# Two cross-attention layers, soft mixture of experts and gated feed-forward block

A Trainium2 kernel in Tile, and a series of changes to it. Each change is traced through the code, then its result is given.

The kernel keeps all tokens in `x_sb` and runs layer-0 attention in one Python-unrolled loop of 8 * B + 12 = 76 steps, followed by the expert stage, a second attention layer and a feed-forward block. In each step `scores` issues, where the index lies from 0 to 63, the query-major products for index h and the key-major products for index h - 6; in every fourth step `pair_maxima` and, for index h - 10, `values` follow, before and after the functions registered for the step in `whole`. `keys0` and `values0` return closures that are kept in `halves` for the following step, and `values` returns a `turn_back` closure in the same way. The helpers `matmul` and `transpose` keep the Tensor instructions issued through them in program order, while most Vector and Scalar work may move ahead when it is ready. PSUM is split into two "big" tiles, three "mm" tiles and one "o" tile, and a tile waits at its first write until a slot of its tag is released.

## The inputs

The reference program's inputs, by name, type and shape:

~~~text
x: float32 [8, 256, 256]
ctx_768: float32 [8, 256, 192]
mask_BxS2_bf1: bool [8, 256]
L0_xattn_Wq: float32 [256, 256]
L0_xattn_Wk: float32 [192, 256]
L0_xattn_Wv: float32 [192, 256]
L0_xattn_Wo: float32 [256, 256]
L0_ffn_norm_gamma: float32 [256]
L0_ffn_slot_norm_gamma: float32 [256]
L0_ffn_slot_embeds: float32 [8, 128, 256]
L0_ffn_w1: float32 [8, 256, 1024]
L0_ffn_b1: float32 [8, 1024]
L0_ffn_w2: float32 [8, 1024, 256]
L0_ffn_b2: float32 [8, 256]
L1_xattn_w_q: float32 [256, 1024]
L1_xattn_w_k: float32 [192, 1024]
L1_xattn_w_v: float32 [192, 1024]
L1_xattn_w_out: float32 [1024, 256]
L1_xattn_b_out: float32 [256]
L1_ffn_W_r: float32 [256, 256]
L1_ffn_W_k: float32 [256, 256]
L1_ffn_W_v: float32 [256, 256]
L1_ffn_mu_r: float32 [256]
L1_ffn_mu_k: float32 [256]
~~~

## The kernel

This version passes the check below. Parts that the changes do not touch are left out, as marked.

~~~python
from contextlib import ExitStack
import concourse.bass as bass
import concourse.tile as tile
from concourse import mybir
from concourse.masks import make_identity
from concourse._compat import with_exitstack
F32 = mybir.dt.float32
U8 = mybir.dt.uint8
AF = mybir.ActivationFunctionType
ALU = mybir.AluOpType
AX = mybir.AxisListType
P = 128
B, S, D, C = 8, 256, 256, 192
NT = B * S // P
H = 16
HD0, HD1 = 16, 64
DA = H * HD1
E, SL, HID = 8, 128, 1024
BIG = float(2.0**100)
EPS = 1e-5
def run_grouped(steps, background, pieces, order, size=2):
    background = list(background)
    groups = [steps[i : i + size] for i in range(0, len(steps), size)]
    depth = max(len(s) for s in steps)
    for n in range(len(groups) + depth - 1):
        for k in order:
            if k is None:
                for piece in background[:pieces]:
                    piece()
                background = background[pieces:]
            elif 0 <= n - k < len(groups):
                for step in groups[n - k]:
                    if k < len(step) and step[k] is not None:
                        step[k]()
# ... lines 35 to 50 left out
def kernel_body(ctx: ExitStack, tc: tile.TileContext, a: dict, out: bass.AP):
    nc = tc.nc
    const = ctx.enter_context(tc.tile_pool(name="const", bufs=1))
    stat = ctx.enter_context(tc.tile_pool(name="stat", bufs=2))
    work = ctx.enter_context(tc.tile_pool(name="work", bufs=2))
    ps = ctx.enter_context(tc.tile_pool(name="ps", bufs=1, space=bass.MemoryType.PSUM))
    def matmul(out, lhsT, rhs, start, stop):
        tc.keep_in_program_order(nc.tensor.matmul(out, lhsT=lhsT, rhs=rhs, start=start, stop=stop))
    def transpose(out, in_):
        tc.keep_in_program_order(nc.tensor.transpose(out, in_, ident))
    def free_transpose(out, in_):
        nc.tensor.transpose(out, in_, ident)
    def ps_big(name):
        return ps.tile([P, 1024], F32, tag="big", bufs=2, name=name)
    def ps_mm(name):
        return ps.tile([P, 512], F32, tag="mm", bufs=3, name=name)
    def ps_o(name):
        return ps.tile([P, 512], F32, tag="o", bufs=1, name=name)
    moe_stats = {}
    x_sb = const.tile([P, NT, D], F32, name="x_sb")
    ctx0T = const.tile([P, B * S], F32, name="ctx0T")
    ctx1T = const.tile([P, B * S], F32, name="ctx1T")
    ident = const.tile([P, P], F32, name="ident")
    gam = const.tile([P, 2], F32, name="gam")
    sgam = const.tile([P, 2], F32, name="sgam")
    b1 = const.tile([P, E, HID // P], F32, name="b1")
    anyk = const.tile([P, B], F32, name="anyk")
    epsb = const.tile([P, 1], F32, name="epsb")
    make_identity(nc, ident)
    nc.gpsimd.memset(epsb, EPS)
    def load_x(p):
        nc.sync.dma_start(
            x_sb[:, 4 * p : 4 * p + 4, :],
            a["x"][512 * p : 512 * (p + 1), :].rearrange("(t p) d -> p t d", p=P),
        )
    def ln_half(half, name):
        mv = stat.tile([P, 8, 2], F32, tag="mv", name=f"mv_{name}")
        for i in range(8):
            st = stat.tile([P, 6], F32, tag="bst", bufs=4, name=f"bst_{name}_{i}")
            nc.vector.bn_stats(st, x_sb[:, half * 8 + i, :])
            nc.vector.bn_aggr(mv[:, i, :], st)
        rstd = stat.tile([P, 8], F32, tag="rstd", name=f"rstd_{name}")
        nc.scalar.activation(rstd, mv[:, :, 1], AF.Sqrt, bias=epsb)
        nc.vector.reciprocal(rstd, rstd)
        return mv, rstd
    def ln_pair(p, name):
        mv = stat.tile([P, 4, 2], F32, tag="mvp", bufs=4, name=f"mvp_{name}")
        for i in range(4):
            st = stat.tile([P, 6], F32, tag="bst", bufs=4, name=f"bst_{name}_{i}")
            nc.vector.bn_stats(st, x_sb[:, 4 * p + i, :])
            nc.vector.bn_aggr(mv[:, i, :], st)
        rstd = stat.tile([P, 4], F32, tag="rstdp", bufs=4, name=f"rstdp_{name}")
        nc.scalar.activation(rstd, mv[:, :, 1], AF.Sqrt, bias=epsb)
        nc.vector.reciprocal(rstd, rstd)
        return mv, rstd
    def moe_mean(g):
        mv = stat.tile([P, 4, 2], F32, tag="mvp", bufs=4, name=f"mvp_moe_{g}")
        for i in range(4):
            st = stat.tile([P, 6], F32, tag="bst", bufs=4, name=f"bst_moe_{g}_{i}")
            nc.vector.bn_stats(st, x_sb[:, 4 * g + i, :])
            nc.vector.bn_aggr(mv[:, i, :], st)
        moe_stats[g] = mv
    def moe_scale(groups):
        got = []
        for g in groups:
            mv = moe_stats[g]
            roots = stat.tile([P, 2, 4], F32, tag="roots", bufs=3, name=f"roots_{g}")
            for i, (bias, scale) in enumerate(((epsb, 1.0), (0.0, float(D)))):
                tc.keep_in_program_order(
                    nc.scalar.activation(
                        roots[:, i, :], mv[:, :, 1], AF.Sqrt, bias=bias, scale=scale
                    )
                )
            got.append((g, mv, roots))
        for g, mv, roots in got:
            scl = stat.tile([P, 4], F32, tag="scl", bufs=3, name=f"scl_{g}")
            rstd = stat.tile([P, 4], F32, tag="rstdm", bufs=3, name=f"rstdm_{g}")
            nc.vector.reciprocal(rstd, roots[:, 0, :])
            nc.vector.tensor_tensor(scl, roots[:, 1, :], rstd, ALU.mult)
            nc.vector.tensor_scalar(scl, scl, 1e-12, None, ALU.max)
            nc.vector.reciprocal(scl, scl)
            nc.vector.scalar_tensor_tensor(scl, scl, 16.0, rstd, ALU.mult, ALU.mult)
            moe_stats[g] = mv, scl
    def normed(b, mv, scl, name, of=8):
        xh = work.tile([P, 2, D], F32, tag="xh", bufs=3, name=f"xh_{name}_{b}")
        for t in range(2):
            i = (2 * b + t) % of
            nc.vector.tensor_scalar(
                xh[:, t, :],
                x_sb[:, 2 * b + t, :],
                mv[:, i, 0:1],
                scl[:, i : i + 1],
                ALU.subtract,
# ... lines 144 to 146 left out
    def transposed(xh, name, turn=None):
        pt = ps_mm(f"pt_{name}")
        for c in range(2):
            for t in range(2):
                (turn or free_transpose)(
                    pt[:, c * 256 + t * P : c * 256 + (t + 1) * P],
                    xh[:, t, c * P : (c + 1) * P])
        return pt.rearrange("p (c n) -> p c n", c=2)
    moe_pool = ExitStack()
    snT = moe_pool.enter_context(tc.tile_pool(name="snp", bufs=1)).tile(
        [P, 2, E * SL], F32, name="snT"
    )
    pr = moe_pool.enter_context(tc.tile_pool(name="pr", bufs=1, side="right"))
    def moe_tiles(pool, i):
        return dict(
            CT=pool.tile([P, 2, E, S], F32, name=f"CT_{i}"),
            slots=[pool.tile([P, 512], F32, name=f"slots_{i}_{e}") for e in range(E)],
            w1=pool.tile([P, 2, HID], F32, name=f"w1_{i}"),
            w2=pool.tile([P, HID // P, D], F32, name=f"w2_{i}"),
            b2=pool.tile([P, D], F32, name=f"b2_{i}"),
        )
    def load_expert(to, e):
        nc.sync.dma_start(to["w1"], a["w1"][e].rearrange("(c p) f -> p c f", p=P))
        nc.sync.dma_start(to["w2"], a["w2"][e].rearrange("(c p) f -> p c f", p=P))
        nc.sync.dma_start(to["b2"], a["b2"][e].partition_broadcast(P))
    moe_sets = [moe_tiles(pr, 0)]
    with ExitStack() as l0:
        w0 = l0.enter_context(tc.tile_pool(name="w0", bufs=1))
        p0 = l0.enter_context(tc.tile_pool(name="p0", bufs=2))
        def load_ctx(p):
            cols = slice(512 * p, 512 * (p + 1))
            nc.sync.dma_start(ctx0T[:, cols], a["ctxT"][0:P, cols])
            for h in range(2):
                nc.sync.dma_start(ctx1T[64 * h : 64 * h + 64, cols], a["ctxT"][P:C, cols])
        wk = w0.tile([P, 2, 512], F32, name="wk")
# ... lines 182 to 186 left out
        maskb = w0.tile([P, B * S], U8, name="maskb")
        nc.scalar.dma_start(maskb, a["mask"].partition_broadcast(P))
        cq = w0.tile([P, 1], F32, name="cq")
        nc.scalar.dma_start(cq, a["cq"])
        wq = w0.tile([P, 2, 512], F32, name="wq")
        nc.scalar.dma_start(wq, a["wq0"].rearrange("(c p) f -> p c f", p=P))
        wv = w0.tile([P, 2, D], F32, name="wv")
# ... lines 194 to 200 left out
        wo = w0.tile([P, 2, D], F32, name="wo")
# ... lines 202 to 207 left out
        se = w0.tile([P, E, D], F32, name="se")
# ... lines 209 to 215 left out
        krows = w0.tile([P, B * S], F32, name="krows")
        kscale = stat.tile([P, B], F32, tag="kscale", bufs=1, name="kscale")
        kshift = stat.tile([P, B], F32, tag="kshift", bufs=1, name="kshift")
        ones = stat.tile([P, 1], F32, tag="kones", bufs=1, name="kones")
# ... lines 220 to 222 left out
        def key_rows(p):
            for b in (2 * p, 2 * p + 1):
                nc.vector.tensor_scalar(
                    krows[:, S * b : S * (b + 1)],
                    maskb[:, S * b : S * (b + 1)],
                    kscale[:, b : b + 1],
                    kshift[:, b : b + 1],
                    ALU.mult,
                    ALU.add,
                )
        key_rows(0)
        qscale = stat.tile([P, B], F32, tag="qscale", bufs=1, name="qscale")
        nc.vector.tensor_scalar(qscale, anyk, HD0**-0.5, None, ALU.mult)
        ssq = stat.tile([P, E], F32, tag="ssq", bufs=1, name="ssq")
        def slot_sum(e):
            sq = work.tile([P, 2, D], F32, tag="xh", bufs=3, name=f"sq_{e}")
            nc.vector.tensor_tensor(sq[:, 0, :], se[:, e, :], se[:, e, :], ALU.mult)
            nc.vector.tensor_reduce(ssq[:, e : e + 1], sq[:, 0, :], AX.X, ALU.add)
        def slot_scale():
            nc.scalar.activation(ssq, ssq, AF.Sqrt)
            nc.vector.tensor_scalar(ssq, ssq, 1e-12, None, ALU.max)
            nc.vector.reciprocal(ssq, ssq)
            nc.vector.tensor_scalar(ssq, ssq, 16.0, None, ALU.mult)
        def slot_piece(e2):
            sn = work.tile([P, 2, D], F32, tag="xh", bufs=3, name=f"sn_{e2}")
            for t in range(2):
                e = 2 * e2 + t
                nc.vector.tensor_scalar(
                    sn[:, t, :], se[:, e, :], ssq[:, e : e + 1], None, ALU.mult
                )
            pt = transposed(sn, f"sn_{e2}", transpose)
            for c in range(2):
                nc.vector.tensor_scalar(
                    snT[:, c, e2 * 256 : (e2 + 1) * 256],
                    pt[:, c, :],
                    sgam[:, c : c + 1],
                    None,
                    ALU.mult,
                )
        Vs = [w0.tile([P, 2, H, 32], F32, name=f"V0_{i}") for i in range(2)]
# ... lines 263 to 265 left out
        NMs = [w0.tile([P, 2, 4, P], F32, name=f"NM0_{i}") for i in range(2)]
        for m in NMs:
            nc.gpsimd.memset(m, 0.0)
        tos = []
        def keys0(p, t2):
            if t2 == 0:
                KT = p0.tile([P, 4, 512], F32, tag="KT", bufs=2, name=f"KT0_{p}")
                tos[2 * p]["KT"] = tos[2 * p + 1]["KT"] = KT
            KT = tos[2 * p]["KT"]
            tok = slice(512 * p, 512 * (p + 1))
            pk = [ps_mm(f"k0_{p}_{t2}_{h}") for h in range(2)]
            cols = [slice((2 * t2 + h) * P, (2 * t2 + h + 1) * P) for h in range(2)]
            for h in range(2):
                matmul(
                    pk[h], lhsT=wk[:, 0, cols[h]], rhs=ctx0T[:, tok], start=True, stop=False
                )
            def halves():
                for h in range(2):
                    r = slice(64 * h, 64 * h + 64)
                    matmul(
                        pk[h], lhsT=wk[r, 1, cols[h]], rhs=ctx1T[r, tok], start=False, stop=True
                    )
                for h in range(2):
                    tc.keep_in_program_order(
                        nc.vector.tensor_tensor(
                            KT[:, 2 * t2 + h, :], pk[h], krows[:, tok], ALU.add
                        )
                    )
            return halves
        def values0(b):
            V = tos[b]["V"] = Vs[b % 2]
            pv = [ps_mm(f"v0_{b}_{h}") for h in range(2)]
            tok = [slice(S * b + h * P, S * b + (h + 1) * P) for h in range(2)]
            for h in range(2):
                matmul(
                    pv[h][:, :D], lhsT=ctx0T[:, tok[h]], rhs=wv[:, 0, :], start=True, stop=False
                )
            def halves():
                for h in range(2):
                    r = slice(64 * h, 64 * h + 64)
                    matmul(
                        pv[h][:, :D],
                        lhsT=ctx1T[r, tok[h]],
                        rhs=wv[r, 1, :],
                        start=False,
                        stop=True,
                    )
                for h in range(2):
                    nc.scalar.copy(
                        V[:, h, :, 0:HD0], pv[h][:, :D].rearrange("p (h d) -> p h d", h=H)
                    )
            return halves
        def tokens0(b):
            xT = tos[b]["xT"] = p0.tile([P, 2, S], F32, tag="xT", bufs=2, name=f"xT0_{b}")
            mv, rstd = stats0[b // 2]
            pt = transposed(normed(b, mv, rstd, "l0", of=4), f"x0_{b}", transpose)
            nc.scalar.copy(xT, pt)
        def queries0(b, t2):
            if t2 == 0:
                tos[b]["QT"] = p0.tile([P, 4, S], F32, tag="QT", bufs=3, name=f"QT0_{b}")
            pq = ps_mm(f"q0_{b}_{t2}").rearrange("p (t n) -> p t n", t=2)
            for i in range(2):
                t = 2 * t2 + i
                for c in range(2):
                    matmul(
                        pq[:, i, :],
                        lhsT=wq[:, c, t * P : (t + 1) * P],
                        rhs=tos[b]["xT"][:, c, :],
                        start=(c == 0),
                        stop=(c == 1),
                    )
            nc.scalar.activation(
                tos[b]["QT"][:, 2 * t2 : 2 * t2 + 2, :],
                pq,
                AF.Identity,
                bias=cq,
                scale=qscale[:, b : b + 1],
            )
        def scores(q, k):
# ... lines 345 to 349 left out
            if k:
                b, t, kc = k
                for j in range(4):
                    r = slice(32 * j, 32 * j + HD0 + 2)
                    matmul(
                        sc[j // 2][:, j % 2, 1, :],
                        lhsT=tos[b]["KT"][r, t, b % 2 * S + kc * P : b % 2 * S + (kc + 1) * P],
                        rhs=tos[b]["QT"][r, t, :],
                        start=True,
                        stop=True,
                    )
            if q:
                b, t, qb = q
                for j in range(4):
                    r = slice(32 * j, 32 * j + HD0 + 1)
                    matmul(
                        sc[j // 2][:, j % 2, 0, :],
                        lhsT=tos[b]["QT"][r, t, qb * P : (qb + 1) * P],
                        rhs=tos[b]["KT"][r, t, b % 2 * S : (b % 2 + 1) * S],
                        start=True,
                        stop=True,
                    )
            if k:
                ex = p0.tile([P, 4, S], F32, tag="ex", bufs=6, name="ex_" + "_".join(map(str, k)))
                tos[k[0]][f"ex{k[1]}{k[2]}"] = ex
            for i in range(2):
                if q:
                    nc.vector.tensor_reduce(
                        NMs[(2 * b + t // 2) % 2][
                            :, qb, t, HD0 + 1 + 64 * i : 64 * i + 64 : 32
                        ],
                        sc[i][:, :, 0, :],
# ... lines 382 to 385 left out
                if k:
                    tc.keep_in_program_order(
                        nc.scalar.activation(
                            ex[:, 2 - 2 * i : 4 - 2 * i, :], sc[1 - i][:, :, 1, :], AF.Exp
                        )
                    )
        def pair_maxima(b, t2, to):
            pt = ps_mm(f"nm_{b}_{t2}").rearrange("p (t q) -> p t q", t=2)
            nm = NMs[(2 * b + t2) % 2]
            for i in range(2):
                for qb in range(2):
                    transpose(pt[:, i, qb * P : (qb + 1) * P], nm[:, qb, 2 * t2 + i, :])
            qt = to["QT"][:, 2 * t2 : 2 * t2 + 2, :]
            tc.keep_in_program_order(nc.vector.tensor_tensor(qt, pt, qt, ALU.add))
        def values(b, t2, to):
            po = ps_o(f"o_{b}_{t2}").rearrange("p (t q) -> p t q", t=2)
# ... lines 402 to 412 left out
            if t2 == 0:
                to["ot"] = p0.tile([P, 2, S], F32, tag="ot", bufs=2, name=f"ot_{b}")
            zt = p0.tile([P, 2, 8, 32], F32, tag="zt", bufs=1, name=f"zt_{b}_{t2}")
            zs = p0.tile([P, 8, 2, HD0], F32, tag="zs", bufs=2, name=f"zs_{b}_{t2}")
            rz = stat.tile([P, 2, 8], F32, tag="rz0", bufs=2, name=f"rz_{b}_{t2}")
# ... lines 418 to 427 left out
            def turn_back():
                tc.keep_in_program_order(
                    nc.vector.transpose(to["ot"][:, t2, :], zs.rearrange("p s i d -> p (s i d)"))
                )
            return turn_back
        def project(b, qb, to):
            if qb == 0:
                to["po"] = ps_mm(f"po_{b}").rearrange("p (q d) -> p q d", q=2)
            for t in range(2):
                matmul(
                    to["po"][:, qb, :],
                    lhsT=to["ot"][:, t, qb * P : (qb + 1) * P],
                    rhs=wo[:, t, :],
                    start=(t == 0),
                    stop=(t == 1),
                )
            if qb == 1:
                nc.vector.tensor_tensor(
                    x_sb[:, 2 * b : 2 * b + 2, :],
                    to["po"],
                    x_sb[:, 2 * b : 2 * b + 2, :],
                    ALU.add,
                )
        whole = {}
        def at(h, f):
            whole.setdefault(h, []).append(f)
        stats0 = [ln_pair(0, "l0_0")]
        tos += [{} for b in range(B)]
        keys0(0, 0)()
        tokens0(0)
        queries0(0, 0)
        at(0, lambda: keys0(0, 1))
        at(1, lambda: queries0(0, 1))
        at(1, lambda: tokens0(1))
        at(2, lambda: values0(0))
        at(3, lambda: queries0(1, 0))
        at(5, lambda: queries0(1, 1))
        at(9, lambda: values0(1))
        for p in range(1, 4):
            h, b = 16 * (p - 1), 2 * p
            for f, k in zip(
                (lambda b=b: tokens0(b), lambda b=b: queries0(b, 0), lambda b=b: queries0(b, 1)),
                (0, 5, 7) if h else (5, 6, 7),
            ):
                at(h + k, f)
            at(h + 2, lambda p=p: key_rows(p))
            at(h + 4, lambda p=p: keys0(p, 0))
            at(h + 8, lambda b=b: tokens0(b + 1))
            at(h + 12, lambda p=p: keys0(p, 1))
            at(h + 13, lambda b=b: queries0(b + 1, 0))
            at(h + 15, lambda b=b: queries0(b + 1, 1))
            at(h + 17, lambda b=b: values0(b))
            at(h + 25, lambda b=b: values0(b + 1))
        stats0 += [ln_pair(p, f"l0_{p}") for p in range(1, 4)]
        for e in range(E):
            at(1 + e // 2, lambda e=e: slot_sum(e))
        at(5, slot_scale)
        for g in range(3):
            at(16 * g + 28, lambda g=g: moe_mean(g))
        at(30, lambda: moe_scale([0]))
        at(63, lambda: moe_scale([1, 2]))
        for e2 in range(4):
            at(17 + 8 * e2, lambda e2=e2: slot_piece(e2))
        for b in range(B):
            for qb in range(2):
                at(8 * b + 19, lambda b=b, qb=qb: project(b, qb, tos[b]))
        lgs = [[se[:, 4 * t + 2 * m : 4 * t + 2 * m + 2, :] for m in range(2)] for t in range(2)]
        lgs = [[v.rearrange("p e d -> p (e d)") for v in u] for u in lgs]
        ems = [krows[:, 0:1024], krows[:, 1024:2048], wk.rearrange("p c f -> p (c f)")]
        dt = wq
        set0 = moe_sets[0]
        rzn0 = stat.tile([P, 4], F32, tag="rzn", bufs=2, name="rzn_0")
        turn_of_em = [0]
        def next_em():
            turn_of_em[0] += 1
            return ems[turn_of_em[0] % 3]
        def routing0(b):
            st = {}
            def prepare():
                mv, scl = moe_stats[0]
                st["xh"] = normed(b, mv, scl, "moe", of=4)
                pt = transposed(st["xh"], f"xm_{b}", transpose)
                st["xnT"] = p0.tile([P, 2, S], F32, tag="xT", bufs=2, name=f"xnT_{b}")
                for c in range(2):
                    nc.vector.tensor_scalar(
                        st["xnT"][:, c, :], pt[:, c, :], gam[:, c : c + 1], None, ALU.mult
                    )
            def by_token(t, m):
                if m == 0:
                    st["nm"] = stat.tile([P, 4], F32, tag="nm", bufs=4, name=f"nmn_{b}_{t}")
# ... lines 518 to 529 left out
                if m == 1:
                    nc.vector.tensor_tensor(nm[:, 2:3], nm[:, 0:1], nm[:, 1:2], ALU.min)
                    en = st[f"en{t}"] = next_em()
                    z = stat.tile([P, 4], F32, tag="zm", bufs=4, name=f"zn_{b}_{t}")
                    for i in range(2):
                        nc.scalar.activation(
                            en[:, i * 512 : (i + 1) * 512],
                            lgs[t][i],
                            AF.Exp,
                            bias=nm[:, 2:3],
                            accum_out=z[:, i : i + 1],
                        )
                    nc.vector.tensor_tensor(z[:, 2:3], z[:, 0:1], z[:, 1:2], ALU.add)
                    nc.vector.reciprocal(rzn0[:, 2 * b + t : 2 * b + t + 1], z[:, 2:3])
            def turn_token(t):
                for m in range(2):
                    pt = ps_mm(f"ptn_{b}_{t}_{m}")
                    for i in range(4):
                        e = 4 * m + i
                        transpose(
                            pt[:, i * P : (i + 1) * P], st[f"en{t}"][:, e * P : (e + 1) * P]
                        )
                    nc.vector.tensor_copy(
                        set0["CT"][:, b, 4 * m : 4 * m + 4, t * P : (t + 1) * P],
                        pt.rearrange("p (e n) -> p e n", e=4),
                    )
            def by_slot(q):
                es = st[f"es{q}"] = next_em().rearrange("p (i n) -> p i n", i=4)
                nm = stat.tile([P, 4], F32, tag="nm", bufs=4, name=f"nms_{b}_{q}")
                z = stat.tile([P, 4], F32, tag="zm", bufs=4, name=f"zs_{b}_{q}")
                for h in range(2):
# ... lines 561 to 570 left out
                    for i in range(2):
                        k = 2 * h + i
                        nc.scalar.activation(
                            es[:, k, :],
                            pl[:, i, :],
                            AF.Exp,
                            bias=nm[:, k : k + 1],
                            accum_out=z[:, k : k + 1],
                        )
# ... lines 580 to 583 left out
            def turn_slot(q):
                for t in range(2):
                    pt = ps_mm(f"pts_{b}_{q}_{t}")
                    for i in range(4):
                        transpose(
                            pt[:, i * P : (i + 1) * P],
                            st[f"es{q}"][:, i, t * P : (t + 1) * P],
                        )
                    nc.scalar.copy(dt[:, t, :], pt)
# ... lines 593 to 607 left out
                        None,
                        ALU.mult,
                    )
            return prepare, by_token, turn_token, by_slot, turn_slot, fill
        for b, plan in enumerate(
            (
                "P47 T48.00 T49.01 U51.0 T52.10 T53.11 S54.0 U55.1 S55.1 D56.0 F57.00 F57.01 "
                "D58.1 F60.10 F61.11",
                "P59 T63.00 T64.01 T65.10 U66.0 T68.11 S68.0 U69.1 S69.1 D70.0 F71.00 F72.01 "
                "D73.1 F74.10 F75.11",
            )
        ):
            does = dict(zip("PTUSDF", routing0(b)))
            for step in plan.split():
                when, _, args = step[1:].partition(".")
                at(int(when), lambda f=does[step[0]], args=args: f(*map(int, args)))
        at(50, lambda: load_expert(set0, 0))
        turn_back, halves = None, []
        for h in range(8 * B + 12):
            q, k = [
                (i // 8, i % 8 // 2, i % 2) if 0 <= i < 8 * B else None for i in (h, h - 6)
            ]
            if q or k:
                scores(q, k)
            if turn_back:
# ... lines 633 to 637 left out
            if k % 4 == 0 and 0 <= k < 8 * B:
                pair_maxima(k // 8, k % 8 // 4, tos[k // 8])
            halves = [g for g in [f() for f in whole.get(h, ())] if g]
            k = h - 10
            if k % 4 == 0 and 0 <= k < 8 * B:
                turn_back = values(k // 8, k % 8 // 4, tos[k // 8])
    xat_stats = {}
    with ExitStack() as l0f:
        pm = l0f.enter_context(tc.tile_pool(name="pm", bufs=2))
        moe_sets.append(moe_tiles(l0f.enter_context(tc.tile_pool(name="po", bufs=1)), 1))
        def routing(g):
            CT = moe_sets[g % 2]["CT"]
            rzn = stat.tile([P, 4], F32, tag="rzn", bufs=2, name=f"rzn_{g}")
            slots = moe_sets[g % 2]["slots"]
            mv, scl = moe_stats[g]
            steps = []
            for bl in range(2):
                b = 2 * g + bl
                st = {}
                def prepare(b=b, st=st):
                    st["xh"] = normed(b, mv, scl, "moe", of=4)
                    pt = transposed(st["xh"], f"xm_{b}")
                    xnT = pm.tile([P, 2, S], F32, tag="xnT", name=f"xnT_{b}")
                    for c in range(2):
                        nc.vector.tensor_scalar(
                            xnT[:, c, :], pt[:, c, :], gam[:, c : c + 1], None, ALU.mult
                        )
                    st["xnT"] = xnT
                def by_token(t, b=b, bl=bl, st=st):
# ... lines 667 to 676 left out
                    nm = stat.tile([P, 4], F32, tag="nm", bufs=4, name=f"nmn_{b}_{t}")
                    nc.vector.tensor_reduce(nm[:, 0:1], pl, AX.X, ALU.max, negate=True)
                    en = pm.tile([P, 1024], F32, tag="em", bufs=4, name=f"en_{b}_{t}")
                    z = stat.tile([P, 4], F32, tag="zm", bufs=4, name=f"zn_{b}_{t}")
                    nc.scalar.activation(
                        en, pl, AF.Exp, bias=nm[:, 0:1], accum_out=z[:, 0:1]
                    )
                    nc.vector.reciprocal(rzn[:, 2 * bl + t : 2 * bl + t + 1], z[:, 0:1])
                    st[f"en{t}"] = en
                    for m in range(2):
                        lg = pm.tile([P, 512], F32, tag="lg", bufs=6, name=f"lg_{b}_{t}_{m}")
# ... lines 688 to 703 left out
                def by_slot(q, b=b, st=st):
# ... lines 705 to 712 left out
                    nm = stat.tile([P, 4], F32, tag="nm", bufs=4, name=f"nms_{b}_{q}")
                    nc.vector.tensor_reduce(nm, pl, AX.X, ALU.max, negate=True)
                    es = pm.tile([P, 1024], F32, tag="em", bufs=4, name=f"es_{b}_{q}")
                    es = es.rearrange("p (i n) -> p i n", i=4)
                    z = stat.tile([P, 4], F32, tag="zm", bufs=4, name=f"zs_{b}_{q}")
                    for i in range(4):
                        nc.scalar.activation(
                            es[:, i, :],
                            pl[:, i, :],
                            AF.Exp,
                            bias=nm[:, i : i + 1],
                            accum_out=z[:, i : i + 1],
                        )
# ... lines 726 to 730 left out
                def turn_slot(q, b=b, st=st):
                    dt = pm.tile([P, 2, 512], F32, tag="dt", bufs=2, name=f"dt_{b}_{q}")
                    for t in range(2):
                        pt = ps_mm(f"pts_{b}_{q}_{t}")
                        for i in range(4):
                            nc.tensor.transpose(
                                pt[:, i * P : (i + 1) * P],
                                st[f"es{q}"][:, i, t * P : (t + 1) * P],
                                ident,
                            )
                        nc.vector.tensor_copy(dt[:, t, :], pt)
                    st[f"dt{q}"] = dt
                def fill(q, b=b, bl=bl, st=st):
                    for c in range(2):
# ... lines 745 to 753 left out
                        for i in range(4):
# ... lines 755 to 760 left out
                            )
                steps.append([prepare])
                for t in range(2):
                    steps.append([lambda f=by_token, t=t: f(t), lambda f=turn_token, t=t: f(t)])
                for q in range(2):
                    steps.append(
                        [
                            lambda f=by_slot, q=q: f(q),
# ... lines 769 to 774 left out
            for n in range(len(steps) + depth - 1):
                for k in range(depth):
                    if 0 <= n - k < len(steps) and k < len(steps[n - k]):
                        pieces.append(steps[n - k][k])
            return pieces, CT, rzn
        late = []
        def experts(g):
            slots = moe_sets[g % 2]["slots"]
            eos, cur = [], {}
            def up(e, hc):
# ... lines 785 to 801 left out
                ht = pm.tile([P, 256], F32, tag="ht", bufs=14, name=f"ht_{g}_{e}_{hc}")
                nc.scalar.activation(ht, ph, AF.Gelu, bias=b1[:, e, hc : hc + 1])
                c_["ht"].append(ht)
            def down(e, k):
                c_, b = cur[e], k // 4
# ... lines 807 to 816 left out
                if k == 7:
# ... lines 818 to 820 left out
                    )
                    eos.append(eo)
            def piece(e, hc):
                up(e, hc)
                if late:
                    late.pop(0)()
                if hc == HID // P - 1:
                    late.extend(lambda k=k: down(e, k) for k in range(8))
            return [lambda e=e, hc=hc: piece(e, hc) for e in range(E) for hc in range(8)], eos
        def combine(g, bl, t, eos, CT, rzn):
# ... lines 831 to 840 left out
            nc.vector.scalar_tensor_tensor(
                x_sb[:, n, :],
                pc[:, :D],
                rzn[:, 2 * bl + t : 2 * bl + t + 1],
                x_sb[:, n, :],
                ALU.mult,
                ALU.add,
            )
        def finish(g, eos, CT, rzn):
            pieces = [
                lambda bl=bl, t=t: combine(g, bl, t, eos, CT, rzn)
                for bl in range(2)
                for t in range(2)
            ]
            def stats():
                xat_stats[g] = ln_pair(g, f"xat_{g}")
            return pieces + [stats]
        CT, rzn = set0["CT"], rzn0
        ending = []
        for g in range(4):
            work_, eos = experts(g)
            here = (eos, CT, rzn)
            side = list(ending)
            if g < 3:
                if g == 2:
                    moe_mean(3)
                    moe_scale([3])
                pieces, CT, rzn = routing(g + 1)
                side += pieces
            for n, piece in enumerate(work_):
                piece()
                if n % 2 == 1 and n > 8 and side:
                    side.pop(0)()
# ... lines 874 to 880 left out
    with ExitStack() as l1:
        w1p = l1.enter_context(tc.tile_pool(name="w1p", bufs=1))
        p1 = l1.enter_context(tc.tile_pool(name="p1", bufs=2))
        wq = w1p.tile([P, 2, DA], F32, name="wq1")
        nc.sync.dma_start(wq, a["wq1"].rearrange("(c p) f -> p c f", p=P))
        wk = w1p.tile([P, 2, DA], F32, name="wk1")
# ... lines 887 to 889 left out
        wv = w1p.tile([P, 2, DA], F32, name="wv1")
# ... lines 891 to 893 left out
        wo = w1p.tile([P, DA // P, D], F32, name="wo1")
        nc.sync.dma_start(wo, a["wo1"].rearrange("(c p) f -> p c f", p=P))
        bo = w1p.tile([P, D], F32, name="bo1")
        nc.sync.dma_start(bo, a["bo1"].partition_broadcast(P))
        def keys(p, t2):
            if t2 == 0:
                for b in (2 * p, 2 * p + 1):
                    projs[b][0]["KT"] = (
                        p1.tile([P, 8, 512], F32, tag="KT", bufs=2, name=f"KT1_{p}")
                        if b == 2 * p
                        else projs[b - 1][0]["KT"]
                    )
            KT = projs[2 * p][0]["KT"]
# ... lines 907 to 913 left out
            def halves():
                for h in range(2):
                    r = slice(64 * h, 64 * h + 64)
                    matmul(
                        pk[h], lhsT=wk[r, 1, cols[h]], rhs=ctx1T[r, tok], start=False, stop=True
                    )
                nc.scalar.copy(KT[:, 2 * t2, :], pk[0])
                nc.vector.tensor_copy(KT[:, 2 * t2 + 1, :], pk[1])
            return halves
        def proj1(b):
            to = {}
            def xt_piece():
                mv, rstd = xat_stats[b // 2]
                pt = transposed(normed(b, mv, rstd, "l1", of=4), f"x1_{b}", transpose)
                to["xT"] = p1.tile([P, 2, S], F32, tag="xT", bufs=1, name=f"xT1_{b}")
                nc.vector.tensor_copy(to["xT"], pt)
                for t in range(2):
                    nc.gpsimd.tensor_tensor(
                        x_sb[:, 2 * b + t, :], x_sb[:, 2 * b + t, :], bo, ALU.add
                    )
            def q_piece(t2):
                if t2 == 0:
                    to["QT"] = p1.tile([P, 8, S], F32, tag="QT", bufs=2, name=f"QT1_{b}")
# ... lines 937 to 950 left out
            def values_of(u):
                if u == 0:
                    to["V"] = p1.tile([P, 2, DA], F32, tag="V", bufs=2, name=f"V1_{b}")
# ... lines 954 to 964 left out
                def halves():
                    for h in range(2):
                        r = slice(64 * h, 64 * h + 64)
                        matmul(
                            pv[h],
                            lhsT=ctx1T[r, t0 : t0 + P],
                            rhs=wv[r, 1, cols[h]],
                            start=False,
                            stop=True,
                        )
                    nc.scalar.copy(to["V"][:, u, cols[0]], pv[0])
                    nc.vector.tensor_copy(to["V"][:, u, cols[1]], pv[1])
# ... lines 977 to 979 left out
        def steps1(b, to):
            steps = []
            blk = {}
            for t in range(8):
                tag = f"1_{b}_{t}"
                st = {}
                def scores(t=t, tag=tag, st=st):
                    sc = ps_big(f"sc_{tag}").rearrange("p (h q k) -> p h q k", h=2, q=2)
                    for qb in range(2):
                        for i in range(2):
                            r = slice(64 * i, 64 * i + 64)
                            matmul(
                                sc[:, i, qb, :],
                                lhsT=to["QT"][r, t, qb * P : (qb + 1) * P],
                                rhs=to["KT"][r, t, b % 2 * S : (b % 2 + 1) * S],
                                start=True,
                                stop=True,
                            )
                    nm = stat.tile([P, 2, 2], F32, tag="nm1", bufs=4, name=f"nm_{tag}")
                    nc.vector.tensor_reduce(nm, sc, AX.X, ALU.max, negate=True)
                    ex = p1.tile([P, 2, 2, S], F32, tag="ex", bufs=6, name=f"ex_{tag}")
                    z = stat.tile([P, 2, 2], F32, tag="z1", bufs=4, name=f"z_{tag}")
                    for qb in range(2):
                        for i in range(2):
                            nc.scalar.activation(
                                ex[:, i, qb, :],
                                sc[:, i, qb, :],
                                AF.Exp,
                                bias=nm[:, i, qb : qb + 1],
                                accum_out=z[:, i, qb : qb + 1],
                            )
                    st["ex"], st["z"] = ex, z
                def norm(tag=tag, st=st):
                    rz = stat.tile([P, 2, 2], F32, tag="rz1", bufs=4, name=f"rz_{tag}")
                    nc.vector.reciprocal(rz, st["z"])
                    ex = st["ex"].rearrange("p h q k -> p (h q) k")
                    nc.gpsimd.tensor_tensor(
                        ex,
                        ex,
                        rz.rearrange("p h q -> p (h q)").unsqueeze(2).to_broadcast([P, 4, S]),
                        ALU.mult,
                    )
                def transposes(tag=tag, st=st):
                    et = p1.tile([P, 2, 2, S], F32, tag="et", bufs=4, name=f"et_{tag}")
                    for i in range(2):
                        pt = ps_mm(f"pe_{tag}_{i}").rearrange("p (c q) -> p c q", c=2)
                        for qb in range(2):
                            for c in range(2):
                                transpose(
                                    pt[:, c, qb * P : (qb + 1) * P],
                                    st["ex"][:, i, qb, c * P : (c + 1) * P])
                        nc.vector.tensor_copy(et[:, i, :, :], pt)
                    st["et"] = et
                def values(t=t, tag=tag, st=st):
                    if t == 0:
                        blk["ot"] = p1.tile([P, 8, S], F32, tag="ot", bufs=2, name=f"ot_{tag}")
# ... lines 1036 to 1047 left out
                    if t % 2 == 1:
                        nc.scalar.copy(blk["ot"][:, t - 1 : t + 1, :], blk["o"])
                def project(tag=tag):
                    po = ps_mm(f"po_{tag}").rearrange("p (q d) -> p q d", q=2)
                    for qb in range(2):
                        for c in range(8):
                            matmul(
                                po[:, qb, :],
                                lhsT=blk["ot"][:, c, qb * P : (qb + 1) * P],
                                rhs=wo[:, c, :],
                                start=(c == 0),
                                stop=(c == 7),
                            )
                    nc.vector.tensor_tensor(
                        x_sb[:, 2 * b : 2 * b + 2, :], po, x_sb[:, 2 * b : 2 * b + 2, :], ALU.add
                    )
                def normed_scores(scores=scores, norm=norm):
                    scores()
                    norm()
# ... lines 1067 to 1073 left out
        def stage(k, n):
            for step in groups[n] if 0 <= n < len(groups) else ():
                if k < len(step):
                    step[k]()
# ... lines 1078 to 1100 left out
    with ExitStack() as l1f:
        wf = l1f.enter_context(tc.tile_pool(name="wf", bufs=1))
        pf_ = l1f.enter_context(tc.tile_pool(name="pf", bufs=2))
        wts = {}
        for n in ("wrT", "wkT", "wvT"):
            wts[n] = wf.tile([P, 2, D], F32, name=f"sb_{n}")
            nc.sync.dma_start(wts[n], a[n].rearrange("(c p) f -> p c f", p=P))
        mu = wf.tile([P, 4], F32, name="mu")
        nc.sync.dma_start(mu[:, 0:2], a["mu_r"])
        nc.sync.dma_start(mu[:, 2:4], a["mu_k"])
        omu = wf.tile([P, 4], F32, name="omu")
# ... lines 1112 to 1114 left out
        for b in range(B):
            st = {}
            def mix(b=b, st=st):
                mv, rstd = ffn_stats[b // 4]
                pt = transposed(normed(b, mv, rstd, "ffn"), f"xf_{b}")
                yT = pf_.tile([P, 2, S + 1], F32, tag="yT", name=f"yT_{b}")
                nc.gpsimd.memset(yT[:, :, 0:1], 0.0)
                nc.vector.tensor_copy(yT[:, :, 1 : S + 1], pt)
                for k, n in enumerate(("r", "k")):
                    m = pf_.tile([P, 2, S], F32, tag=f"x{n}", name=f"x{n}_{b}")
# ... lines 1125 to 1138 left out
            def keys(b=b, st=st):
# ... lines 1140 to 1149 left out
                ka = pf_.tile([P, 512], F32, tag="ka", name=f"ka_{b}")
# ... lines 1151 to 1163 left out
                r = pf_.tile([P, 512], F32, tag="rs", name=f"rs_{b}")
                nc.scalar.activation(r, pr, AF.Sigmoid)
                st["rs"] = r
            def values(b=b, st=st):
# ... lines 1168 to 1177 left out
                y = pf_.tile([P, 2, D], F32, tag="y", name=f"y_{b}")
# ... lines 1179 to 1226 left out
def kernel(**inputs):
# ... lines 1228 to 1232 left out
    for name, v in _layout(inputs).items():
        arrays[f"in_{name}_dram"] = v
        aps[name] = nc.dram_tensor(
            f"in_{name}_dram", v.shape, mybir.dt.from_np(v.dtype), kind="ExternalInput"
        ).ap()
    out = nc.dram_tensor("out_0_dram", (B * S, D), F32, kind="ExternalOutput").ap()
# ... lines 1239 to 1243 left out
~~~

## The check

Each version is built for the chip and then run in the instruction-level simulator with its race detector on. The run must end, and the outputs must be finite and agree with the reference within bounds. A version can fail by a data race (a PSUM bank conflict among them), a semaphore race, a deadlock, NaN or inf, wrong values, a read of memory that it has not written, or a refusal by the build. The simulator fills memory that was never written with NaN and refuses most reads of bytes that still belong to an earlier tile. Tile gives a tile its slot at its first write; tiles of one tag take their slots in the order in which the code first writes them, while other ready work may be reordered; a deadlock over slots is found when the kernel is built.

## Change 1, to the kernel above

~~~diff
--- before.py
+++ after.py
@@ -465,19 +465,17 @@
         at(9, lambda: values0(1))
         for p in range(1, 4):
             h, b = 16 * (p - 1), 2 * p
-            for f, k in zip(
-                (lambda b=b: tokens0(b), lambda b=b: queries0(b, 0), lambda b=b: queries0(b, 1)),
-                (0, 5, 7) if h else (5, 6, 7),
-            ):
-                at(h + k, f)
+            at(h, lambda b=b: tokens0(b))
             at(h + 2, lambda p=p: key_rows(p))
+            at(h + 3, lambda b=b: queries0(b, 0))
             at(h + 4, lambda p=p: keys0(p, 0))
+            at(h + 5, lambda b=b: queries0(b, 1))
+            at(h + 15, lambda b=b: values0(b))
+            at(h + 23, lambda b=b: values0(b + 1))
             at(h + 8, lambda b=b: tokens0(b + 1))
+            at(h + 13, lambda b=b: queries0(b + 1, 0))
             at(h + 12, lambda p=p: keys0(p, 1))
-            at(h + 13, lambda b=b: queries0(b + 1, 0))
             at(h + 15, lambda b=b: queries0(b + 1, 1))
-            at(h + 17, lambda b=b: values0(b))
-            at(h + 25, lambda b=b: values0(b + 1))
         stats0 += [ln_pair(p, f"l0_{p}") for p in range(1, 4)]
         for e in range(E):
             at(1 + e // 2, lambda e=e: slot_sum(e))
~~~

The change moves tokens0, queries0 and values0 for later batches to earlier steps and reorders their registration in whole. Two things are to be checked: whether the two "xT" and three "QT" slots come free in first-write order, with QT0_4 starting at step 19 while scores reads QT0_1 through step 21, and whether values0(b) writes Vs[b % 2] only after values has finished with batch b - 2.

`xT0_0` is written before the loop, `xT0_2` at step 0, and `xT0_1` at step 1 after `queries0(0, 1)` has read `xT0_0`. Later `tokens0` calls also follow the last read of the slot they take, so "xT" holds. `QT0_4` is first written by the Scalar `activation` of `queries0(4, 0)` at step 19. `scores` takes `k` from h - 6, so batch 1 is read through step 21. `QT0_1`, `QT0_2` and `QT0_3` hold all three slots.

The waiting activation leaves `q0_4_0` in one "mm" slot. `pair_maxima(2, 0)` holds another, `keys0(2, 0)` at step 20 takes the last for `pk[0]`, and `pk[1]` has none. `matmul` keeps program order, so step 21 stays behind it. Vector should empty `nm_2_0`, but that add is kept in program order behind step 20's last `tensor_reduce`, which follows the `Exp` of the same `sc[1]` that program order keeps behind the waiting activation. Vector has filled "xh" with `xh_l0_5`, `sn_1`, `xh_l0_6`, so `sn_2` waits too, until PE transposes of step 24. Scalar, PE and Vector wait in a circle.

`values0(b)` stands at 8b - 1, after `values(b - 2, 1)` at 8b - 2, so `Vs` is safe.

Verdict: it deadlocks.

Result: the version deadlocked.

~~~text
DeadlockException: Deadlock detected!
Tile sn_2_1227 (needed by I-1228, InstTensorScalarPtr from kernel.py::250) is waiting for a slot of tag 'xh' of pool 'work' (bufs=3); all of that tag's slots are held by sn_1_968, xh_l0_5_944, xh_l0_6_1203.
Tile QT0_4_796 (needed by I-802, InstActivation from kernel.py::337) is waiting for a slot of tag 'QT' of pool 'p0' (bufs=3); all of that tag's slots are held by QT0_1_352, QT0_2_359, QT0_3_608.
Tile k0_2_0_1_832 (needed by I-834, InstMatmult from kernel.py::58) is waiting for a slot of tag 'mm' of pool 'ps' (bufs=3); all of that tag's slots are held by k0_2_0_0_831, nm_2_0_824, q0_4_0_797.
If the tiles on a line above must be live at the same time, raise bufs= for their tag or give some of them another tag.
  line 1237, in kernel: with _tile.TileContext(nc) as tc:
~~~

## Change 2, to the kernel above

~~~diff
--- before.py
+++ after.py
@@ -472,12 +472,12 @@
                 at(h + k, f)
             at(h + 2, lambda p=p: key_rows(p))
             at(h + 4, lambda p=p: keys0(p, 0))
+            at(h + 15, lambda b=b: values0(b))
+            at(h + 23, lambda b=b: values0(b + 1))
             at(h + 8, lambda b=b: tokens0(b + 1))
+            at(h + 13, lambda b=b: queries0(b + 1, 0))
             at(h + 12, lambda p=p: keys0(p, 1))
-            at(h + 13, lambda b=b: queries0(b + 1, 0))
             at(h + 15, lambda b=b: queries0(b + 1, 1))
-            at(h + 17, lambda b=b: values0(b))
-            at(h + 25, lambda b=b: values0(b + 1))
         stats0 += [ln_pair(p, f"l0_{p}") for p in range(1, 4)]
         for e in range(E):
             at(1 + e // 2, lambda e=e: slot_sum(e))
~~~

The change runs values0 two steps earlier for batches 2 to 7 and registers it before the other work of those steps. Two things are to be checked: whether the last values call reading Vs[b % 2] for batch b - 2 precedes the halves that overwrite it, and whether three "mm" slots suffice while two pv tiles stay open beside queries0 at steps such as 15 and 23.

With h = 16 * (p - 1), both new entries put `values0(b)` at step 8b - 1. Its `halves` closure, which holds the `nc.scalar.copy` into `V`, is kept for step 8b. `values(b - 2, 1)` is called when h - 10 equals 8(b - 2) + 4, at step 8b - 2. The reads of `Vs[b % 2]` for batch b - 2 thus precede the overwrite in program order, and Tile's dependency tracking makes the copy wait for them. The new contents are needed from `values(b, 0)` at 8b + 10.

Step 15 runs `values0(2)` and then `queries0(3, 1)`; step 23 runs `values0(3)` and then `queries0(4, 1)`. Two `pv` tiles occupy two "mm" slots and `pq` takes the third. `pq` is emptied by one Scalar `activation` into a "QT" tile that already has its slot. `QT0_3` got it at step 13, after `scores` of that step made the last read of `QT0_0`; `QT0_4` got it at step 21, after the last read of `QT0_1`. That activation needs no `halves` and no other "mm" tile, so the third slot comes free. At step 47 the `pt` of P47 follows, and at step 55 the tiles of U55.1 and S55.1; Vector or Scalar empties each without `halves`.

Verdict: it passes the check.

Result: the version passed the check.

## Change 3, to the kernel above

~~~diff
--- before.py
+++ after.py
@@ -103,26 +103,22 @@
         nc.scalar.activation(rstd, mv[:, :, 1], AF.Sqrt, bias=epsb)
         nc.vector.reciprocal(rstd, rstd)
         return mv, rstd
-    def moe_mean(g):
-        mv = stat.tile([P, 4, 2], F32, tag="mvp", bufs=4, name=f"mvp_moe_{g}")
-        for i in range(4):
-            st = stat.tile([P, 6], F32, tag="bst", bufs=4, name=f"bst_moe_{g}_{i}")
-            nc.vector.bn_stats(st, x_sb[:, 4 * g + i, :])
-            nc.vector.bn_aggr(mv[:, i, :], st)
-        moe_stats[g] = mv
-    def moe_scale(groups):
+    def moe_scales(groups):
         got = []
         for g in groups:
-            mv = moe_stats[g]
+            mv = stat.tile([P, 4, 2], F32, tag="mvp", bufs=4, name=f"mvp_moe_{g}")
+            for i in range(4):
+                st = stat.tile([P, 6], F32, tag="bst", bufs=4, name=f"bst_moe_{g}_{i}")
+                nc.vector.bn_stats(st, x_sb[:, 4 * g + i, :])
+                nc.vector.bn_aggr(mv[:, i, :], st)
             roots = stat.tile([P, 2, 4], F32, tag="roots", bufs=3, name=f"roots_{g}")
-            for i, (bias, scale) in enumerate(((epsb, 1.0), (0.0, float(D)))):
-                tc.keep_in_program_order(
-                    nc.scalar.activation(
-                        roots[:, i, :], mv[:, :, 1], AF.Sqrt, bias=bias, scale=scale
-                    )
-                )
-            got.append((g, mv, roots))
-        for g, mv, roots in got:
+            got.append((mv, roots))
+        for mv, roots in got:
+            nc.scalar.activation(roots[:, 0, :], mv[:, :, 1], AF.Sqrt, bias=epsb)
+            tc.keep_in_program_order(
+                nc.scalar.activation(roots[:, 1, :], mv[:, :, 1], AF.Sqrt, scale=float(D))
+            )
+        for g, (mv, roots) in zip(groups, got):
             scl = stat.tile([P, 4], F32, tag="scl", bufs=3, name=f"scl_{g}")
             rstd = stat.tile([P, 4], F32, tag="rstdm", bufs=3, name=f"rstdm_{g}")
             nc.vector.reciprocal(rstd, roots[:, 0, :])
@@ -482,10 +478,8 @@
         for e in range(E):
             at(1 + e // 2, lambda e=e: slot_sum(e))
         at(5, slot_scale)
-        for g in range(3):
-            at(16 * g + 28, lambda g=g: moe_mean(g))
-        at(30, lambda: moe_scale([0]))
-        at(63, lambda: moe_scale([1, 2]))
+        at(28, lambda: moe_scales([0]))
+        at(61, lambda: moe_scales([1, 2]))
         for e2 in range(4):
             at(17 + 8 * e2, lambda e2=e2: slot_piece(e2))
         for b in range(B):
@@ -863,8 +857,7 @@
             side = list(ending)
             if g < 3:
                 if g == 2:
-                    moe_mean(3)
-                    moe_scale([3])
+                    moe_scales([3])
                 pieces, CT, rzn = routing(g + 1)
                 side += pieces
             for n, piece in enumerate(work_):
~~~

The change merges moe_mean and moe_scale into moe_scales, called at steps 28 and 61 and before routing(3), keeping only the second Sqrt in program order. Two things are to be checked: whether bn_stats for each group reads x_sb after project has updated both its batches, and whether the "mvp" and "roots" slots are released in first-write order with the first Sqrt free to move.

Group g reads `x_sb` tiles 4g to 4g + 3, which are batches 2g and 2g + 1, and `project` of batch b stands at 8b + 19. Group 0 needs batch 1 at step 27 and is called at 28. Groups 1 and 2 need batches 3 and 5 at steps 43 and 59 and are called at 61. Group 3 is called after the loop, where batch 7 was projected at 75. Every `bn_stats` therefore follows both adds in program order, and Tile makes it wait for them.

The four "mvp" slots first go to the four `ln_pair` tiles, last read by `tokens0` of batches 1, 3, 5 and 7 at steps 1, 8, 24 and 40. The tiles of groups 0, 1 and 2 come next, at 28, 61 and 61: the first finds three slots free, and at 61 at most group 0's tile still holds one. Group 3's tile is first written where `moe_mean(3)` wrote it before. "roots" has three slots and a call holds two tiles at most; each is finished with once the `reciprocal` and the multiplication have read it. The two Sqrt calls write separate rows, `roots[:, 0, :]` and `roots[:, 1, :]`, and the Vector reads depend on both. Their mutual order therefore changes neither values nor slots.

Verdict: it passes the check.

Result: the version passed the check.

## Change 4, on top of change 3

~~~diff
--- before.py
+++ after.py
@@ -463,28 +463,28 @@
             h, b = 16 * (p - 1), 2 * p
             for f, k in zip(
                 (lambda b=b: tokens0(b), lambda b=b: queries0(b, 0), lambda b=b: queries0(b, 1)),
-                (0, 5, 7) if h else (5, 6, 7),
+                (0, 3, 5) if h else (5, 6, 7),
             ):
                 at(h + k, f)
             at(h + 2, lambda p=p: key_rows(p))
             at(h + 4, lambda p=p: keys0(p, 0))
+            at(h + 15, lambda b=b: values0(b))
+            at(h + 23, lambda b=b: values0(b + 1))
             at(h + 8, lambda b=b: tokens0(b + 1))
+            at(h + 13, lambda b=b: queries0(b + 1, 0))
             at(h + 12, lambda p=p: keys0(p, 1))
-            at(h + 13, lambda b=b: queries0(b + 1, 0))
             at(h + 15, lambda b=b: queries0(b + 1, 1))
-            at(h + 17, lambda b=b: values0(b))
-            at(h + 25, lambda b=b: values0(b + 1))
         stats0 += [ln_pair(p, f"l0_{p}") for p in range(1, 4)]
         for e in range(E):
             at(1 + e // 2, lambda e=e: slot_sum(e))
         at(5, slot_scale)
-        at(28, lambda: moe_scales([0]))
-        at(61, lambda: moe_scales([1, 2]))
+        at(26, lambda: moe_scales([0]))
+        at(60, lambda: moe_scales([1, 2]))
         for e2 in range(4):
             at(17 + 8 * e2, lambda e2=e2: slot_piece(e2))
         for b in range(B):
             for qb in range(2):
-                at(8 * b + 19, lambda b=b, qb=qb: project(b, qb, tos[b]))
+                at(8 * b + 17, lambda b=b, qb=qb: project(b, qb, tos[b]))
         lgs = [[se[:, 4 * t + 2 * m : 4 * t + 2 * m + 2, :] for m in range(2)] for t in range(2)]
         lgs = [[v.rearrange("p e d -> p (e d)") for v in u] for u in lgs]
         ems = [krows[:, 0:1024], krows[:, 1024:2048], wk.rearrange("p c f -> p (c f)")]
@@ -617,7 +617,7 @@
                 at(int(when), lambda f=does[step[0]], args=args: f(*map(int, args)))
         at(50, lambda: load_expert(set0, 0))
         turn_back, halves = None, []
-        for h in range(8 * B + 12):
+        for h in range(8 * B + 11):
             q, k = [
                 (i // 8, i % 8 // 2, i % 2) if 0 <= i < 8 * B else None for i in (h, h - 6)
             ]
~~~

The change moves queries0, values0, moe_scales and project to earlier steps and shortens the main loop to 8 * B + 11 iterations. Two things are to be checked: whether QT0_4, first written from step 19, can obtain one of three "QT" slots while scores reads QT0_1 through step 21, and whether every step registered in whole, up to F75.11 of the second plan, falls inside the loop.

`queries0(4, 0)` now stands at step 16 + 3 = 19, and its Scalar `activation` is the first write of `QT0_4`. `scores` takes `k` from h - 6, so `QT0_1` is read through step 21, `QT0_2` through 29 and `QT0_3` through 37. All three slots are taken, and the activation waits for the matmuls of step 21.

Meanwhile `q0_4_0` keeps an "mm" slot, `nm_2_0` of `pair_maxima(2, 0)` a second and `pk[0]` of `keys0(2, 0)`, step 20, the third. `pk[1]` has none, and program order holds step 21 behind it. The add that frees `nm_2_0` is on Vector, kept in program order behind step 20's last `tensor_reduce`, which follows the `Exp` of the same `sc[1]` that program order keeps behind the waiting activation. Vector has filled "xh" with `xh_l0_5`, `sn_1` and `xh_l0_6`, so `sn_2` waits too, for PE transposes from step 24 on. The circle is closed.

The loop now ends at step 74. `project` for batch 7 at 73 is inside, but `F75.11` is not, so one `fill` call is lost. That is a second fault; the slot deadlock already stops the build.

Verdict: it deadlocks.

Result: the version deadlocked.

~~~text
DeadlockException: Deadlock detected!
Tile sn_2_1227 (needed by I-1228, InstTensorScalarPtr from kernel.py::246) is waiting for a slot of tag 'xh' of pool 'work' (bufs=3); all of that tag's slots are held by sn_1_968, xh_l0_5_944, xh_l0_6_1203.
Tile QT0_4_802 (needed by I-808, InstActivation from kernel.py::333) is waiting for a slot of tag 'QT' of pool 'p0' (bufs=3); all of that tag's slots are held by QT0_1_342, QT0_2_427, QT0_3_608.
Tile k0_2_0_1_832 (needed by I-834, InstMatmult from kernel.py::58) is waiting for a slot of tag 'mm' of pool 'ps' (bufs=3); all of that tag's slots are held by k0_2_0_0_831, nm_2_0_824, q0_4_0_803.
If the tiles on a line above must be live at the same time, raise bufs= for their tag or give some of them another tag.
  line 1232, in kernel: with _tile.TileContext(nc) as tc:
~~~

## Change 5, on top of change 3

~~~diff
--- before.py
+++ after.py
@@ -468,23 +468,23 @@
                 at(h + k, f)
             at(h + 2, lambda p=p: key_rows(p))
             at(h + 4, lambda p=p: keys0(p, 0))
+            at(h + 15, lambda b=b: values0(b))
+            at(h + 23, lambda b=b: values0(b + 1))
             at(h + 8, lambda b=b: tokens0(b + 1))
+            at(h + 13, lambda b=b: queries0(b + 1, 0))
             at(h + 12, lambda p=p: keys0(p, 1))
-            at(h + 13, lambda b=b: queries0(b + 1, 0))
             at(h + 15, lambda b=b: queries0(b + 1, 1))
-            at(h + 17, lambda b=b: values0(b))
-            at(h + 25, lambda b=b: values0(b + 1))
         stats0 += [ln_pair(p, f"l0_{p}") for p in range(1, 4)]
         for e in range(E):
             at(1 + e // 2, lambda e=e: slot_sum(e))
         at(5, slot_scale)
-        at(28, lambda: moe_scales([0]))
-        at(61, lambda: moe_scales([1, 2]))
+        at(26, lambda: moe_scales([0]))
+        at(60, lambda: moe_scales([1, 2]))
         for e2 in range(4):
             at(17 + 8 * e2, lambda e2=e2: slot_piece(e2))
         for b in range(B):
             for qb in range(2):
-                at(8 * b + 19, lambda b=b, qb=qb: project(b, qb, tos[b]))
+                at(8 * b + 17, lambda b=b, qb=qb: project(b, qb, tos[b]))
         lgs = [[se[:, 4 * t + 2 * m : 4 * t + 2 * m + 2, :] for m in range(2)] for t in range(2)]
         lgs = [[v.rearrange("p e d -> p (e d)") for v in u] for u in lgs]
         ems = [krows[:, 0:1024], krows[:, 1024:2048], wk.rearrange("p c f -> p (c f)")]
@@ -605,10 +605,10 @@
             return prepare, by_token, turn_token, by_slot, turn_slot, fill
         for b, plan in enumerate(
             (
-                "P47 T48.00 T49.01 U51.0 T52.10 T53.11 S54.0 U55.1 S55.1 D56.0 F57.00 F57.01 "
-                "D58.1 F60.10 F61.11",
-                "P59 T63.00 T64.01 T65.10 U66.0 T68.11 S68.0 U69.1 S69.1 D70.0 F71.00 F72.01 "
-                "D73.1 F74.10 F75.11",
+                "P47 T48.00 T51.01 T52.10 T53.11 U54.0 U55.1 S55.0 S56.1 D57.0 F59.00 F60.01 "
+                "D62.1 F64.10 F66.11",
+                "P58 T61.00 T63.01 T65.10 T67.11 U67.0 S68.0 U69.1 S69.1 D70.0 F71.00 F72.01 "
+                "D73.1 F74.10 F74.11",
             )
         ):
             does = dict(zip("PTUSDF", routing0(b)))
@@ -617,7 +617,7 @@
                 at(int(when), lambda f=does[step[0]], args=args: f(*map(int, args)))
         at(50, lambda: load_expert(set0, 0))
         turn_back, halves = None, []
-        for h in range(8 * B + 12):
+        for h in range(8 * B + 11):
             q, k = [
                 (i // 8, i % 8 // 2, i % 2) if 0 <= i < 8 * B else None for i in (h, h - 6)
             ]
~~~

The change moves values0, moe_scales and project earlier, rewrites both routing0 plans, and shortens the main loop to 8 * B + 11 iterations. Two things are to be checked: whether each ems buffer and dt is fully read by turn_token, turn_slot or fill before its next write under the new plans, and whether three "mm" slots suffice at step 55, where values0(7) meets U55.1 and S55.0.

`next_em` is called at T51.01, T53.11, S55.0, S56.1, T63.01, T67.11, S68.0 and S69.1, taking `ems` entries 1, 2, 0, 1, 2, 0, 1, 2. Entry 1 is read by U54.0 before S56.1 and by D62.1 before S68.0. Entry 2 is read by U55.1 before T63.01 and by U67.0 before S69.1. Entry 0 is read by D57.0 before T67.11. `dt` is written by D57.0, D62.1, D70.0 and D73.1; the fills between them end at F60.01, F66.11 and F72.01. Every read precedes the next write in program order. `keys0(3, 1)` last uses `wk` and `krows` at steps 44 and 45, before the first new write at 51.

At step 55 `values0(7)` is registered first and its two `pv` tiles hold two "mm" slots. U55.1 passes two `pt` tiles through the third, each emptied by a Vector `tensor_copy` into `CT`. Each `pl` of S55.0 is emptied by `Exp` into free entry 0. Neither needs `halves`.

`project` for batch 7 at 73 and F74.11 are inside the 75 steps. `moe_scales` at 26 and 60 follows `project` at 25 and 57.

Verdict: it passes the check.

Result: the version passed the check.

## Change 6, on top of change 5

~~~diff
--- before.py
+++ after.py
@@ -454,20 +454,18 @@
         queries0(0, 0)
         at(0, lambda: keys0(0, 1))
         at(1, lambda: queries0(0, 1))
-        at(1, lambda: tokens0(1))
         at(2, lambda: values0(0))
-        at(3, lambda: queries0(1, 0))
-        at(5, lambda: queries0(1, 1))
+        at(3, lambda: tokens0(1))
+        at(6, lambda: queries0(1, 0))
+        at(8, lambda: queries0(1, 1))
         at(9, lambda: values0(1))
         for p in range(1, 4):
             h, b = 16 * (p - 1), 2 * p
-            for f, k in zip(
-                (lambda b=b: tokens0(b), lambda b=b: queries0(b, 0), lambda b=b: queries0(b, 1)),
-                (0, 5, 7) if h else (5, 6, 7),
-            ):
-                at(h + k, f)
+            at(h, lambda b=b: tokens0(b))
             at(h + 2, lambda p=p: key_rows(p))
+            at(h + 3, lambda b=b: queries0(b, 0))
             at(h + 4, lambda p=p: keys0(p, 0))
+            at(h + 5, lambda b=b: queries0(b, 1))
             at(h + 15, lambda b=b: values0(b))
             at(h + 23, lambda b=b: values0(b + 1))
             at(h + 8, lambda b=b: tokens0(b + 1))
@@ -484,7 +482,7 @@
             at(17 + 8 * e2, lambda e2=e2: slot_piece(e2))
         for b in range(B):
             for qb in range(2):
-                at(8 * b + 17, lambda b=b, qb=qb: project(b, qb, tos[b]))
+                at(8 * b + 19, lambda b=b, qb=qb: project(b, qb, tos[b]))
         lgs = [[se[:, 4 * t + 2 * m : 4 * t + 2 * m + 2, :] for m in range(2)] for t in range(2)]
         lgs = [[v.rearrange("p e d -> p (e d)") for v in u] for u in lgs]
         ems = [krows[:, 0:1024], krows[:, 1024:2048], wk.rearrange("p c f -> p (c f)")]
~~~

The change moves tokens0 and queries0 to new steps and returns project to 8 * b + 19, leaving moe_scales and the loop length as they were. Two things are to be checked: whether moe_scales([0]) at step 26 reads x_sb after project has updated batches 0 and 1, and whether range(8 * B + 11) reaches every step registered in whole, including that of project for batch 7.

`moe_scales([0])` is registered at step 26, while `project` of batch 1 now stands at 8 + 19 = 27. The statistics of `x_sb` tiles 2 and 3 would therefore lack the attention sum. The loop ends at step 74, so F74.11 is inside, but `project` of batch 7 at 56 + 19 = 75 is never called. Both faults give wrong values, which only a run shows.

The build stops earlier. `QT0_4` is first written by the Scalar `activation` of `queries0(4, 0)` at step 16 + 3 = 19, while `QT0_1` is read as `k` through step 21. With `QT0_2` and `QT0_3` all three "QT" slots are held.

The wait keeps `q0_4_0` in an "mm" slot; `nm_2_0` and `pk[0]` of `keys0(2, 0)`, step 20, hold the others. `pk[1]` has none, and PE's program order keeps step 21 behind it. Vector should empty `nm_2_0`, but that add is kept in program order behind step 20's last `tensor_reduce`, which follows the `Exp` of the same `sc[1]` that program order keeps behind the waiting activation. "xh" is full with `xh_l0_5`, `sn_1` and `xh_l0_6`, which PE transposes from step 24 on. Each engine waits for another.

Verdict: it deadlocks.

Result: the version deadlocked.

~~~text
DeadlockException: Deadlock detected!
Tile sn_2_1227 (needed by I-1228, InstTensorScalarPtr from kernel.py::246) is waiting for a slot of tag 'xh' of pool 'work' (bufs=3); all of that tag's slots are held by sn_1_968, xh_l0_5_944, xh_l0_6_1203.
Tile QT0_4_796 (needed by I-802, InstActivation from kernel.py::333) is waiting for a slot of tag 'QT' of pool 'p0' (bufs=3); all of that tag's slots are held by QT0_1_427, QT0_2_352, QT0_3_608.
Tile k0_2_0_1_832 (needed by I-834, InstMatmult from kernel.py::58) is waiting for a slot of tag 'mm' of pool 'ps' (bufs=3); all of that tag's slots are held by k0_2_0_0_831, nm_2_0_824, q0_4_0_797.
If the tiles on a line above must be live at the same time, raise bufs= for their tag or give some of them another tag.
  line 1230, in kernel: with _tile.TileContext(nc) as tc:
~~~
